# A change to a kernel

A Trainium2 kernel in raw Bass. Each change is traced through the code before it is run; then its result is given, and at the end why.

## The inputs

The reference program's inputs, by name, type and shape:

~~~text
x: float32 [3125, 256]
src: int32 [50000]
dst: int32 [50000]
edge_attr_64: float32 [50000, 64]
L0_gnn_W1: float32 [256, 256]
L0_gnn_b1: float32 [256]
L0_gnn_W2: float32 [256, 256]
L0_gnn_b2: float32 [256]
L0_gnn_W3: float32 [256, 256]
L0_gnn_b3: float32 [256]
L1_gnn_Wv: float32 [256, 256]
L1_gnn_bv: float32 [256]
L1_gnn_wq: float32 [256]
L1_gnn_bq: float32 []
L1_gnn_wk: float32 [256]
L1_gnn_bk: float32 []
L2_gnn_eps: float32 []
L2_gnn_ee_w1: float32 [64, 256]
L2_gnn_ee_b1: float32 [256]
L2_gnn_ee_w2: float32 [256, 256]
L2_gnn_ee_b2: float32 [256]
L2_gnn_w1: float32 [256, 1024]
L2_gnn_b1: float32 [1024]
L2_gnn_g1: float32 [1024]
L2_gnn_be1: float32 [1024]
L2_gnn_w2: float32 [1024, 1024]
L2_gnn_b2: float32 [1024]
L2_gnn_g2: float32 [1024]
L2_gnn_be2: float32 [1024]
L2_gnn_w3: float32 [1024, 256]
L2_gnn_b3: float32 [256]
L2_gnn_bn_g: float32 [256]
L2_gnn_bn_b: float32 [256]
L3_gnn_W1: float32 [256, 256]
L3_gnn_a1_src: float32 [256]
L3_gnn_a1_dst: float32 [256]
L3_gnn_b1: float32 [256]
L3_gnn_W2: float32 [256, 256]
L3_gnn_a2_src: float32 [256]
L3_gnn_a2_dst: float32 [256]
L3_gnn_b2: float32 [256]
~~~

## The kernel

This version passes the check below. Parts that the changes do not touch are left out, as marked.

~~~python
import numpy as np
from contextlib import ExitStack
import concourse.bass as bass
from concourse import mybir
F32 = mybir.dt.float32
# ... lines 6 to 11 stand in the diff
N, D, E, EDIM, HID = 3125, 256, 50000, 64, 1024
P = 125
NB = N // P
NPAIR = E // (2 * P)
PAD = 128
LO = 2048.0
BIG = 1e30
LN_EPS = 1e-5
SLOPE = 0.2
# ... lines 21 to 26 stand in the diff
def sb_of(nc, ctx):
    return lambda name, shape, dt: ctx.enter_context(nc.sbuf_tensor(name, shape, dt))
def sem_of(nc, ctx):
    def sem(name):
        TAKEN.append(nc.alloc_semaphore(name))
        return TAKEN[-1]
    return sem
def recycle(nc):
    nc.clear_and_free_semaphores(TAKEN)
    TAKEN.clear()
# ... lines 37 to 43 stand in the diff
        pairs_i = sb("pairs_i", [H, 2, 2 * P], I32)
        pairs = sb("pairs", [H, 2, 2 * P], F32)
        ext = sb("ext", [H, 4], F32)
        diag = sb("diag", [H, 4, H], F32)
# ... lines 48 to 81 stand in the diff
                pool.memset(k.ident[:], 0.0)
                pool.drain()
                pool.affine_select(out=k.ident[:], in_=k.ident[:], compare_op=ALU.not_equal, fill=1.0, base=0,
                                   pattern=[[-1, 128]], channel_multiplier=1)
# ... lines 86 to 93 stand in the diff
                dve.tensor_reduce(ext[:, 0:2], pairs[:], AX.X, ALU.min)
                dve.tensor_reduce(ext[:, 2:4], pairs[:], AX.X, ALU.max)
                dve.wait_ge(s_tab, 1)
                dve.tensor_copy(k.ident16[:], k.ident[0:P, 0:P])
                dve.drain()
# ... lines 99 to 121 stand in the diff
                for s in range(4):
# ... lines 123 to 221 stand in the diff
                    pool.sem_inc(s_seen, 1)
# ... lines 223 to 240 stand in the diff
                dve.drain()
                dve.tensor_tensor(w_in[0:EDIM, 0, :], w_in[0:EDIM, 0, :], w_hi[0:EDIM], ALU.subtract)
                dve.tensor_copy(w_low[EDIM:128], w_in[EDIM:128, 1, :])
                dve.drain()
                dve.tensor_scalar(w_low[0:EDIM], w_in[0:EDIM, 0, :], LO, None, ALU.mult)
                dve.tensor_tensor(w_in[B_LO:B_LO + 1, 1, :], w_in[B_LO:B_LO + 1, 1, :], w_low[B_LO:B_LO + 1], ALU.subtract)
                dve.drain()
                dve.tensor_scalar(w_low[B_LO:B_LO + 1], w_in[B_LO:B_LO + 1, 1, :], LO, None, ALU.mult)
                dve.drain().then_inc(s_set, 1)
# ... lines 250 to 298 stand in the diff
                act.preload_act_table(ACT.Relu)
                act.wait_ge(s_set, 2)
# ... lines 301 to 361 stand in the diff
                        if bank == 4 or bank == 6:
# ... lines 363 to 385 stand in the diff
    with eng.Fori(1, NG) as it:
        for i in range(GB):
            step(it * GB + i, i)
    for i in range(tail):
        step(NB + i, i)
def at(s, lag, first=0):
# ... lines 392 to 401 left out
def stage_first_split(nc, k, ring, parts):
    with ExitStack() as ctx:
        sb, sem = sb_of(nc, ctx), sem_of(nc, ctx)
        g = sb("first_g", [P, NB, D], F32)
        s_deg, s_root, s_g, s_hi = sem("f_deg"), sem("f_root"), sem("f_g"), sem("f_hi")
        with nc.Block() as block:
# ... lines 408 to 412 left out
            def _(act):
                act.wait_ge(s_deg, 1)
                act.activation(k.dinv[:], k.deg1[:], ACT.Sqrt).then_inc(s_root, 1)
                for n, (src, out) in enumerate(zip(groups_of(g), groups_of(parts))):
                    act.wait_ge(s_g, n + 1)
                    act.mul(out[:, :, 0:D], src, 1.0 / LO).then_inc(s_hi, 1)
            @block.vector
            def _(dve):
                dve.tensor_scalar(k.deg1[:], k.deg[:], 1.0, None, ALU.add).then_inc(s_deg, 1)
# ... lines 422 to 426 left out
                for n in range(NG + 1):
                    if n < NG:
                        scale = k.dinv_lo[:, n * GB:(n + 1) * GB].unsqueeze(2).to_broadcast([P, GB, D])
                        dve.tensor_tensor(groups_of(g)[n], groups_of(k.xs)[n], scale, ALU.mult).then_inc(s_g, 1)
# ... lines 431 to 445 left out
        self.passes = 0
# ... lines 447 to 449 left out
def stage_aggregate(nc, k, name, ring, last_pass, parts, finish, w, bias, out_parts=None, rb1=None, eps=None):
    gin = finish == "gin"
    with ExitStack() as ctx:
        sb0, sem0 = sb_of(nc, ctx), sem_of(nc, ctx)
        sb = lambda n, s, d: sb0(f"{name}_{n}", s, d)
        sem = lambda n: sem0(f"{name}_{n}")
        a_ring = ring.tile
        before = ring.passes * NG * 16
# ... lines 458 to 465 left out
        s_w, s_agg, s_zlo, s_z, s_tr, s_zt, s_y, s_post = (sem(x) for x in (
# ... lines 467 to 478 left out
        with nc.Block() as block:
            @block.sync
            def _(sp):
                sp.dma_start(wt[:], w.rearrange("(h p) n -> p h n", h=2)).then_inc(s_w, 16)
                sp.dma_start(brow[:], row_bcast(bias, P, D)).then_inc(s_w, 16)
                if gin:
                    sp.dma_start(rb1row[:], row_bcast(rb1, P, D)).then_inc(s_w, 16)
                    sp.dma_start(eps1[:], row_bcast(eps, P, 1)).then_inc(s_w, 16)
# ... lines 487 to 502 left out
            def _(pe):
                pe.wait_ge(s_w, 16 * nw)
                def step(s, i, it=None):
                    if at(s, 0):
                        pe.wait_ge(ring.loaded[i], before + 16 if it is None else it * 16 + (before + 16))
                        bank = BANK3[i]
# ... lines 509 to 522 left out
                    if at(s, 2):
# ... lines 524 to 527 left out
                        for h in range(2):
                            mm = pe.matmul(ps_y, zt[:, j, h, :], wt[:, h, :], start=(h == 0), stop=(h == 1))
# ... lines 530 to 619 left out
        sb = lambda n, s, d: sb0(f"{name}_{n}", s, d)
        sem = lambda n: sem0(f"{name}_{n}")
# ... lines 622 to 626 left out
        base = sb("base", [P, 2], F32)
        shift = sb("shift", [P, NB], F32)
# ... lines 629 to 631 left out
        s_w, s_x, s_tr, s_xt, s_y, s_h, s_var, s_root, s_wt, s_shift, s_q, s_seen = (sem(x) for x in (
            "w", "x", "tr", "xt", "y", "h", "var", "root", "wt", "shift", "q", "seen"))
# ... lines 634 to 764 left out
        sem = lambda n: sem_of(nc, ctx)(f"{name}_{n}")
        g = sb_of(nc, ctx)(f"{name}_g", [P, 2, GB, D], F32)
        s_var, s_root, s_x, s_g, s_hi, s_lo = (sem(x) for x in ("var", "root", "x", "g", "hi", "lo"))
# ... lines 768 to 803 left out
        sb = lambda n, s, d: sb0(f"{name}_{n}", s, d)
        sem = lambda n: sem0(f"{name}_{n}")
# ... lines 806 to 821 left out
        s_w, s_qmax, s_tr, s_diag, s_bc, s_r, s_e, s_x, s_p, s_pv, s_out, s_set = (sem(v) for v in (
            "w", "qmax", "tr", "diag", "bc", "r", "e", "x", "p", "pv", "out", "set"))
# ... lines 824 to 828 left out
        def chunk(tile, c):
            return tile[0:P, c // GB, :, (c % GB) * P:(c % GB + 1) * P]
# ... lines 831 to 850 left out
                def body(g, last_mask):
                    for n in range(NG):
                        if not last_mask:
                            sp.wait_ge(s_max, g * NB + (NB + GB * (n + 1) + 1))
                            sp.dma_start(masks[:, n], piece(k.m_dram, g + 2, n)).then_inc(s_mask[n], 16)
                        sp.wait_ge(s_p, g * NB + GB * (n + 1))
                        sp.dma_start(counts[:, n], piece(k.a_dram, g + 1, n)).then_inc(s_cnt[n], 16)
# ... lines 858 to 868 left out
                def body(g, first, last):
                    act.wait_ge(s_bc, g + 1)
                    if not first:
                        act.wait_ge(s_e, g * NB)
                    for r in range(2):
                        many, one = spread(r)
                        act.copy(rrow[:, r, 0:4, :], many)
                        act.copy(rrow[:, r, 4, :], one)
                    act.drain().then_inc(s_r, 1)
                    for c in range(NB):
                        if not (first and c < E_SLOTS):
                            act.wait_ge(s_x, g * NB + (c - E_SLOTS + 1))
                        m = e_slot(c)
                        act.activation(e[:, m, 0, :], rrow[:, 0].rearrange("p j n -> p (j n)"), ACT.Exp,
                                       bias=k.q[:, c:c + 1])
                        act.activation(e[:, m, 1, :], rrow[:, 1].rearrange("p j n -> p (j n)"), ACT.Exp,
                                       bias=k.q_slope[:, c:c + 1]).then_inc(s_e, 1)
                        if c == 2 and not first and finish == "relu":
                            relus(g - 1)
# ... lines 888 to 952 left out
                def body(g, first, last):
                    for c in range(NB):
                        dve.wait_ge(s_e, g * NB + (c + 1))
                        m = e_slot(c)
                        if c == 0 and not first:
                            dve.wait_ge(s_p, g * NB)
                        if c >= 2:
                            dve.wait_ge(s_p, g * NB + (c - 1))
                        dve.tensor_tensor(x[:, c % 2].rearrange("p j n -> p (j n)"), e[:, m, 0, :], e[:, m, 1, :],
                                          ALU.max).then_inc(s_x, 1)
                        if not last:
                            for n in maxima(c):
                                greatest(g + 1, n)
                        if c % GB == 0:
                            dve.wait_ge(s_cnt[c // GB], g * 16 + 16)
                        if not (first and c < P_SLOTS):
                            dve.wait_ge(s_pv, g * NB + (c - P_SLOTS + 1))
                        if c == 1 and not first:
                            take(g - 1)
                        dve.wait_ge(s_x, g * NB + (c + 1))
                        dve.scalar_tensor_tensor(p[:, p_slot(c)], x[:, c % 2], 1.0, chunk(counts, c), ALU.min,
                                                 ALU.mult).then_inc(s_p, 1)
                        if 2 <= c < 2 + GB and not first:
                            settle(g - 1, c - 2)
                        if c == AHEAD - 1 and not last:
                            dve.drain().then_inc(s_qmax, 1)
                        if c == AHEAD + 2 and not last:
                            limits(g + 1)
# ... lines 981 to 1004 left out
                def body(g, first, last):
                    for c in range(NB):
                        pe.wait_ge(s_p, g * NB + (c + 1))
                        for j in range(GB):
                            if c == 0 and not first:
                                pe.wait_ge(s_out, (g - 1) * GB + (j + 1))
                            mm = pe.matmul(k.ps[0:P, j, 0:D + 1], p[:, p_slot(c), j, :], k.h[:, c, :],
                                           start=(c == 0), stop=(c == NB - 1))
                        mm.then_inc(s_pv, 1)
                        if c == AHEAD and not last:
                            turn(g + 1)
                        if c == AHEAD + 2 and not last:
                            rows(g + 1)
# ... lines 1018 to 1020 left out
def stage_mlp(nc, k, w):
    KH = HID // 128
    US, WS = 16.0, 64.0
    W2_SLOTS = 4
    with ExitStack() as ctx:
        sb, sem = sb_of(nc, ctx), sem_of(nc, ctx)
# ... lines 1027 to 1031 left out
        rows = sb("m_rows", [P, 2, HID], F32)
# ... lines 1033 to 1046 left out
        s_w, s_in, s_tr0, s_ht = sem("m_w"), sem("m_in"), sem("m_tr0"), sem("m_ht")
# ... lines 1048 to 1055 left out
        s_win = [sem(f"m_win{n}") for n in range(W2_SLOTS)]
# ... lines 1057 to 1067 left out
        with nc.Block() as block:
# ... lines 1069 to 1185 left out
            def _(act):
# ... lines 1187 to 1197 left out
                def turned(l, b, high=False):
                    for c in range(KH):
                        if c % 4 == 0:
                            act.wait_ge(s_tr[l], b * 2 + (c // 4 + 1))
                        act.activation(ut_hi[:, c, :] if high else ut[:, l, c, :], ps_u[:, c // 4, c % 4, :], ACT.Relu,
                                       bias=cols[:, 2 * l + 1, c:c + 1],
                                       scale=cols[:, 2 * l, c:c + 1]).then_inc(s_uhi if high else s_ut[l], 1)
# ... lines 1205 to 1212 left out
                def part(b, begin, end):
# ... lines 1214 to 1238 left out
            def _(dve):
                def scales(l, b):
                    dve.bn_aggr(mv[:, l, :], st[:, l] if l < 2 else st3[:])
                    dve.drain()
                    dve.tensor_scalar(rs[:, l, 0:1], mv[:, l, 1:2], LN_EPS, None, ALU.add).then_inc(s_var[l], 1)
# ... lines 1244 to 1246 left out
                def add_bias(l, b, halves, begin=False):
# ... lines 1248 to 1254 left out
                    part = slice(halves[0] * 512, (halves[-1] + 1) * 512)
                    dve.scalar_tensor_tensor(u[:, l, part].rearrange("p (m n) -> p m n", m=many),
# ... lines 1257 to 1259 left out
                                             ALU.add).then_inc(s_read[l], 1)
# ... lines 1261 to 1268 left out
                def bring(b, begin=False):
                    if not begin:
                        dve.wait_ge(s_tr0, b)
                    dve.tensor_scalar(hin[:], blk(k.y, b), 1.0, None, ALU.mult).then_inc(s_in, 1)
                def out(b):
                    dve.wait_ge(s_mm[2], b + 1)
                    dve.tensor_tensor(r3[:], ps_3, rows3[:, 0, :], ALU.add).then_inc(s_read[2], 1)
# ... lines 1276 to 1291 left out
                def low(b):
                    for m in range(2):
                        half = slice(m * 4, (m + 1) * 4)
                        dve.wait_ge(s_ut[0], b * KH + 4 * (m + 1))
                        dve.tensor_tensor(ut_lo[:, half], ut[:, 0, half], ut_hi[:, half],
                                          ALU.subtract).then_inc(s_ulo, 1)
                def before():
                    bring(0, begin=True)
                    dve.wait_ge(s_w, 16 * 9)
# ... lines 1301 to 1304 left out
                    for c in range(KH):
                        dve.wait_ge(s_whi, c + 1)
                        dve.scalar_tensor_tensor(w2_lo[:, c], w2_in[:, c % W2_SLOTS], WS, w2_hi[:, c], ALU.mult,
                                                 ALU.subtract).then_inc(s_wlo, 1)
                def part(b, begin, end):
# ... lines 1310 to 1325 left out
def stage_last(nc, k, out):
    with ExitStack() as ctx:
        sem = sem_of(nc, ctx)
        s_var, s_root, s_norm, s_store = sem("o_var"), sem("o_root"), sem("o_norm"), sem("o_store")
        rows = out.rearrange("(b p) d -> p b d", p=P)
        with nc.Block() as block:
# ... lines 1332 to 1343 left out
            def _(sp):
                for n in range(NG):
                    sp.wait_ge(s_norm, n + 1)
                    sp.dma_start(rows[:, n * GB:(n + 1) * GB], groups_of(k.xs)[n]).then_inc(s_store, 16)
                sp.wait_ge(s_store, 16 * NG)
def program(nc, ins, outs):
    TAKEN.clear()
    with ExitStack() as ctx:
        sb = sb_of(nc, ctx)
        k = Core()
# ... lines 1354 to 1376 stand in the diff
            ring = Ring(nc, gcn, "a_ring")
            stage_first_split(nc, k, ring, pa)
            stage_aggregate(nc, k, "g1", ring, False, pa, "gcn", ins["W1T"], ins["L0_gnn_b1"], out_parts=pb)
            stage_aggregate(nc, k, "g2", ring, False, pb, "gcn", ins["W2T"], ins["L0_gnn_b2"], out_parts=pa)
# ... lines 1381 to 1415 left out
def kernel(**inputs):
# ... lines 1417 to 1425 left out
    ins = {n: nc.dram_tensor("in_" + n, v.shape, mybir.dt.from_np(v.dtype), kind="ExternalInput").ap()
# ... lines 1427 to 1431 left out
~~~

## The check

Each version is built for the chip and then run in the instruction-level simulator with its race detector on. The run must end, and the outputs must be finite and agree with the reference within bounds. A version can fail by a data race, a semaphore race, a deadlock, NaN or inf, wrong values, a read of memory that it has not written, or a refusal by the build. The simulator fills memory that was never written with NaN and refuses most reads of bytes that still belong to an earlier tile. The race detector takes semaphore waits and drains, with what follows from them, as order. Queue order serves between TensorE's matmuls and transposes, except in the row-tile case below; on another engine it does not order a compute instruction's write after an earlier compute instruction's read, whatever the distance. It also counts as data races, when nothing orders them, two engines on one PSUM bank and 32-partition quadrant, reads included; two matmuls from different row tiles of one tiling mode into one bank and quadrant; and two Pool instructions in which different Q7 cores both read or both write the same 16 partitions, the cores being counted from each operand's start partition. A wait on an engine's compute instruction covers its earlier compute instructions. Most reads of SBUF or PSUM bytes last written under another tensor's name are refused, padding included.

## Change 1, to the kernel above

~~~diff
--- before.py
+++ after.py
@@ -6,6 +6,7 @@
 F16 = mybir.dt.float16
 BF16 = mybir.dt.bfloat16
 I32 = mybir.dt.int32
+U16 = mybir.dt.uint16
 ALU = mybir.AluOpType
 ACT = mybir.ActivationFunctionType
 AX = mybir.AxisListType
@@ -21,6 +22,9 @@
 GB = 5
 NG = NB // GB
 CENTER = 1562
+W, ROW, PASSES = 42, 126, 3
+KEY, FIRST_HIGH = 2600, 13
+MID, MAGIC, LOT = 62, 1.5 * 2 ** 23, 10
 TAKEN = []
 class Core:
     pass
@@ -37,7 +41,7 @@
     nc.all_engine_barrier()
 def row_bcast(vec, parts, n):
     return bass.AP(vec.tensor, vec.offset, [[0, parts], [1, n]])
-def stage_windows(nc, k, dst):
+def stage_windows(nc, k, dst, srcT, dstT):
     with ExitStack() as ctx:
         sb, sem = sb_of(nc, ctx), sem_of(nc, ctx)
         H = NPAIR // 2
@@ -48,34 +52,56 @@
         ones = sb("ones_w", [H, NB], F32)
         blk_lo = sb("blk_lo", [NB, 1], F32)
         blk_hi = sb("blk_hi", [NB, 1], F32)
+        blk_end = sb("blk_end", [NB, 1], F32)
         pair_id = sb("pair_id", [NB, 2, H], F32)
         meets = sb("meets", [NB, 2, H], F32)
+        begin = sb("begin", [NB, 2, H], F32)
+        end = sb("end", [NB, 2, H], F32)
         cand = sb("cand", [NB, 2, 2, H], F32)
-        lohi = sb("lohi", [NB, 2], F32)
-        lohi_i = sb("lohi_i", [NB, 2], I32)
-        s_in, s_tab, s_diag, s_row, s_win, s_out = (sem(x) for x in (
-            "w_in", "w_tables", "w_diag", "w_rows", "w_windows", "w_out"))
+        wide = sb("wide", [NB, 1], F32)
+        fits = sb("fits", [NB, 1], F32)
+        lohi = sb("lohi", [NB, 3], F32)
+        lohi_i = sb("lohi_i", [NB, 3], I32)
+        place_i = sb("place_i", [NB, H, 2], I32)
+        base = sb("base_w", [NB, H, 2], F32)
+        ids_i = sb("ids_i", [P, 2, 2 * NPAIR], I32)
+        src_f = sb("src_f", [P, 2 * NPAIR], F32)
+        high = sb("src_high", [P, 2 * NPAIR], F32)
+        low = sb("src_low", [P, 2 * NPAIR], F16)
+        cut = sb("dst_cut", [P, 2, 2 * NPAIR], F32)
+        lo_iota = sb("lo_iota", [P, PAD], F16)
+        s_in, s_tab, s_diag, s_row, s_win, s_out, s_ids = (sem(x) for x in (
+            "w_in", "w_tables", "w_diag", "w_rows", "w_windows", "w_out", "w_ids"))
         rows = k.ps[0:NB, 0, 0:4 * H].rearrange("p (s h) -> p s h", s=4)
         with nc.Block() as block:
             @block.sync
             def _(sp):
                 sp.dma_start(pairs_i[:], dst.rearrange("(p a e) -> p a e", a=2, e=2 * P)).then_inc(s_in, 16)
+                sp.dma_start(ids_i[:, 0], srcT).then_inc(s_ids, 16)
+                sp.dma_start(ids_i[:, 1], dstT).then_inc(s_ids, 16)
                 sp.wait_ge(s_win, 1)
                 sp.dma_start(k.windows_dram, lohi_i[:]).then_inc(s_out, 16)
-                sp.wait_ge(s_out, 16)
-                sp.dma_start(k.windows[:, 0:2 * NB], k.windows_dram.rearrange("b s -> (b s)")[None, :]).then_inc(s_out, 16)
-                sp.wait_ge(s_out, 32)
+                sp.dma_start(k.place_dram, place_i[:].rearrange("b h a -> b (h a)")).then_inc(s_out, 16)
+                sp.dma_start(k.base_dram, base[:].rearrange("b h a -> b (h a)")).then_inc(s_out, 16)
+                sp.wait_ge(s_out, 48)
+                sp.dma_start(k.windows[:, 0:3 * NB], k.windows_dram.rearrange("b s -> (b s)")[None, :]).then_inc(s_out, 16)
+                for b in range(2):
+                    sp.dma_start(k.place[:, b, :], k.place_dram[b:b + 1]).then_inc(s_out, 16)
+                    sp.dma_start(k.base[:, b, :], row_bcast(k.base_dram[b], P, NPAIR)).then_inc(s_out, 16)
+                sp.wait_ge(s_out, 48 + 5 * 16)
             @block.gpsimd
             def _(pool):
-                pool.memset(k.src_iota[:], 9999.0)
-                pool.drain()
-                pool.iota(k.src_iota[:, :, 0:P], pattern=[[P, NB], [1, P]], base=-CENTER, channel_multiplier=0,
+                pool.iota(k.t_iota[:], pattern=[[KEY, NB], [1, W]], base=0, channel_multiplier=0,
+                          allow_small_or_imprecise_dtypes=True)
+                pool.iota(lo_iota[:], pattern=[[1, PAD]], base=-MID, channel_multiplier=0,
                           allow_small_or_imprecise_dtypes=True)
                 pool.iota(k.dst_iota[:], pattern=[[1, P]], base=0, channel_multiplier=0,
                           allow_small_or_imprecise_dtypes=True)
                 pool.iota(blk_lo[:], pattern=[[0, 1]], base=0, channel_multiplier=P,
                           allow_small_or_imprecise_dtypes=True)
                 pool.iota(blk_hi[:], pattern=[[0, 1]], base=P, channel_multiplier=P,
+                          allow_small_or_imprecise_dtypes=True)
+                pool.iota(blk_end[:], pattern=[[0, 1]], base=P - 1, channel_multiplier=P,
                           allow_small_or_imprecise_dtypes=True)
                 pool.iota(pair_id[:], pattern=[[1, 2], [2, H]], base=1, channel_multiplier=0,
                           allow_small_or_imprecise_dtypes=True)
@@ -86,8 +112,13 @@
                 pool.drain().then_inc(s_tab, 1)
             @block.vector
             def _(dve):
+                def low_ones(tiles):
+                    for n in tiles:
+                        part = slice(n * LOT, (n + 1) * LOT)
+                        dve.tensor_tensor(k.lo_hot[:, part, :], lo_iota[:].unsqueeze(1).to_broadcast([P, LOT, PAD]),
+                                          low[:, part].unsqueeze(2).to_broadcast([P, LOT, PAD]), ALU.is_equal)
                 dve.memset(ones[:], 1.0)
-                dve.memset(k.windows[:, 2 * NB:], 0)
+                dve.memset(k.windows[:, 3 * NB:], 0)
                 dve.wait_ge(s_in, 16)
                 dve.tensor_copy(pairs[:], pairs_i[:])
                 dve.drain()
@@ -99,23 +130,48 @@
                 for s in range(4):
                     dve.tensor_scalar(diag[:, s, :], k.ident[0:H, 0:H], ext[:, s:s + 1], None, ALU.mult)
                 dve.drain().then_inc(s_diag, 1)
+                dve.wait_ge(s_ids, 32)
+                dve.tensor_scalar(src_f[:], ids_i[:, 0], float(-MID), None, ALU.add)
+                dve.tensor_scalar(k.dst_f[:], ids_i[:, 1], float(-CENTER), None, ALU.add)
+                dve.tensor_scalar(cut[:, 0], ids_i[:, 1], 2000.0, None, ALU.min)
+                dve.tensor_scalar(cut[:, 1], ids_i[:, 1], 1000.0, None, ALU.max)
+                dve.drain()
+                dve.tensor_scalar(high[:], src_f[:], 1.0 / P, MAGIC, ALU.mult, ALU.add)
+                dve.drain()
+                dve.tensor_scalar(high[:], high[:], MAGIC, None, ALU.subtract)
+                dve.drain()
+                dve.scalar_tensor_tensor(low[:], high[:], float(-P), src_f[:], ALU.mult, ALU.add)
+                for n in range(2):
+                    dve.scalar_tensor_tensor(k.key[:, n], high[:], float(KEY), cut[:, n], ALU.mult, ALU.add)
+                dve.drain()
                 dve.wait_ge(s_row, 1)
                 dve.tensor_scalar(meets[:], rows[:, 2:4, :], blk_lo[:, 0:1], None, ALU.is_ge)
+                dve.tensor_scalar(begin[:], rows[:, 0:2, :], blk_lo[:, 0:1], blk_lo[:, 0:1], ALU.max, ALU.subtract)
+                dve.tensor_scalar(end[:], rows[:, 2:4, :], blk_end[:, 0:1], blk_lo[:, 0:1], ALU.min, ALU.subtract)
                 dve.drain()
                 dve.scalar_tensor_tensor(meets[:], rows[:, 0:2, :], blk_hi[:, 0:1], meets[:], ALU.is_lt, ALU.mult)
+                dve.scalar_tensor_tensor(end[:], end[:], 0.5 - W, begin[:], ALU.add, ALU.is_gt)
                 dve.drain()
                 dve.scalar_tensor_tensor(cand[:, 0], pair_id[:], float(NPAIR + 1), meets[:], ALU.subtract, ALU.mult)
                 dve.tensor_tensor(cand[:, 1], pair_id[:], meets[:], ALU.mult)
+                dve.tensor_tensor(end[:], end[:], meets[:], ALU.mult)
                 dve.drain()
                 dve.tensor_reduce(lohi[:, 0:1], cand[:, 0], AX.XY, ALU.min)
                 dve.tensor_reduce(lohi[:, 1:2], cand[:, 1], AX.XY, ALU.max)
+                dve.tensor_reduce(wide[:], end[:], AX.XY, ALU.max)
                 dve.drain()
                 dve.tensor_scalar(lohi[:, 0:1], lohi[:, 0:1], float(NPAIR), float(NPAIR - 1), ALU.add, ALU.min)
+                dve.tensor_scalar(fits[:], wide[:], -1.0, 1.0, ALU.mult, ALU.add)
+                dve.tensor_scalar(lohi[:, 2:3], wide[:], float(PASSES - 1), 1.0, ALU.mult, ALU.add)
                 dve.drain()
                 dve.scalar_tensor_tensor(lohi[:, 1:2], lohi[:, 0:1], 1.0, lohi[:, 1:2], ALU.add, ALU.max)
+                dve.tensor_scalar(begin[:], begin[:], float(ROW - W), fits[:, 0:1], ALU.min, ALU.mult)
                 dve.drain()
                 dve.tensor_copy(lohi_i[:], lohi[:])
+                dve.tensor_copy(place_i[:].rearrange("b h a -> b a h"), begin[:])
+                dve.tensor_scalar(base[:].rearrange("b h a -> b a h"), begin[:], blk_lo[:, 0:1], None, ALU.add)
                 dve.drain().then_inc(s_win, 1)
+                low_ones(range(2 * NPAIR // LOT))
             @block.tensor
             def _(pe):
                 pe.wait_ge(s_diag, 1)
@@ -123,99 +179,104 @@
                     mm = pe.matmul(rows[:, s, :], ones[:, :], diag[:, s, :], start=(s == 0), stop=True,
                                    skip_group_check=True)
                 mm.then_inc(s_row, 1)
-def stage_edges(nc, k, srcT, dstT, eaT, ee_w1, ee_b1, x):
+def stage_edges(nc, k, eaT, ee_w1, ee_b1, x):
     SCALE = 16.0
     B_HI, B_LO = EDIM, 96
     with ExitStack() as ctx:
         sb, sem = sb_of(nc, ctx), sem_of(nc, ctx)
-        ids_i = sb("ids_i", [P, 2, 2 * NPAIR], I32)
-        src_f = sb("src_f", [P, 2 * NPAIR], F32)
-        dst_f = sb("dst_f", [P, 2 * NPAIR], F32)
+        dst_row = sb("dst_row", [P, P], F16)
         dst_blk = sb("dst_blk", [P, P], F16)
-        src_hot = sb("src_hot", [P, 2, NB, PAD], F16)
-        dst_hot = sb("dst_hot", [P, 2, P], F16)
-        sum_hot = sb("sum_hot", [P, 2, P], F16)
+        marks = sb("marks", [P, 2, 2, NB, W], F16)
+        dst_hot = sb("dst_hot", [P, 2, 2, P], F16)
         ea = sb("ea", [128, 2, 2 * P], F32)
-        f_hilo = sb("f_hilo", [128, 2, P], F16)
-        f_low = sb("f_low", [B_LO + 1, 2, P], F16)
+        f_hilo = sb("f_hilo", [128, 2, 2, P], F16)
+        f_low = sb("f_low", [B_LO + 1, 2, 2, P], F16)
         w_in = sb("w_in_e", [128, 2, D], F32)
         w_hi = sb("w_hi_e", [128, D], F16)
         w_low = sb("w_low_e", [128, D], F16)
-        r_hi = sb("r_hi", [P, 2, D + 1], F16)
-        r_lo = sb("r_lo", [P, 2, D], F16)
+        r_hi = sb("r_hi", [P, 2, 2, D + 1], F16)
+        r_lo = sb("r_lo", [P, 2, 2, D], F16)
         zero = sb("zero_e", [P, 512], F16)
         a_out = sb("a_out", [128, N], F16)
         m_out = sb("m_out", [128, N], BF16)
         e_out = sb("e_out", [P, D], F32)
-        s_ids, s_w, s_set, s_store, s_mstore = (sem(x) for x in ("e_ids", "e_w", "e_set", "e_store", "e_mstore"))
-        s_ea, s_fhi, s_flo, s_mlp, s_rhi, s_rlo, s_hot, s_acc, s_out_a, s_out_v, s_free, s_masks, s_mfree = (sem(x) for x in (
-            "e_ea", "e_fhi", "e_flo", "e_mlp", "e_rhi", "e_rlo", "e_hot", "e_acc", "e_out_a", "e_out_v", "e_free", "e_masks",
-            "e_mfree"))
-        s_used = [sem("e_used0"), sem("e_used1")]
-        s_sumhot = sem("e_sumhot")
+        s_w, s_set, s_store, s_mstore = (sem(x) for x in ("e_w", "e_set", "e_store", "e_mstore"))
+        s_ea, s_fhi, s_flo, s_mlp, s_rhi, s_rlo, s_marks, s_used, s_acc, s_out_a, s_out_v, s_free, s_masks, s_mfree = (
+            sem(x) for x in ("e_ea", "e_fhi", "e_flo", "e_mlp", "e_rhi", "e_rlo", "e_marks", "e_used", "e_acc", "e_out_a",
+                             "e_out_v", "e_free", "e_masks", "e_mfree"))
+        s_table = sem("e_table")
         s_seen, s_ready = sem("e_seen"), sem("e_ready")
         s_x = sem("e_x")
         mlp = k.ps[0:P, 7, :].rearrange("p (i f) -> p i f", i=2)
         esum = k.ps[0:P, 6, 128:128 + D + 1]
-        def chunk(c):
-            return k.ps[:, c // 4, (c % 4) * P:(c % 4 + 1) * P]
         def next_window(eng, regs, b):
             for n, reg in enumerate(regs):
-                eng.reg_load(reg, k.windows[0:1, 2 * b + n:2 * b + n + 1] if isinstance(b, int)
-                             else k.windows[0:1, bass.ds(b * 2 + n, 1)])
+                eng.reg_load(reg, k.windows[0:1, 3 * b + n:3 * b + n + 1] if isinstance(b, int)
+                             else k.windows[0:1, bass.ds(b * 3 + n, 1)])
         def window_regs(eng, name):
-            regs = [eng.alloc_register(f"{name}_window_{n}") for n in ("lo", "hi")]
+            regs = [eng.alloc_register(f"{name}_window_{n}") for n in ("lo", "hi", "passes")]
             next_window(eng, regs, 0)
             return regs
         def window(eng, regs, b):
             lo = eng.snap(regs[0], min_val=0, max_val=NPAIR - 1)
             hi = eng.snap(regs[1], min_val=1, max_val=NPAIR)
+            passes = eng.snap(regs[2], min_val=1, max_val=PASSES)
             next_window(eng, regs, b + 1)
-            return lo, hi
+            return lo, hi, passes
         def slot_of(tile, t):
             return tile[:, bass.ds(t % 2, 1)].rearrange("p a (i e) -> p (a i) e", i=2)
+        def pair_of(tile, t):
+            return tile[:, bass.ds(t % 2, 1)].rearrange("p a i e -> p (a i) e")
+        def one_of(tile, t, i):
+            return tile[:, bass.ds(t % 2, 1), i, :].rearrange("p a e -> p (a e)")
+        def marks_of(t, i):
+            return marks[:, bass.ds(t % 2, 1), i].rearrange("p a c n -> p (a c) n")
         def dram(t, b):
             return t[b] if isinstance(b, int) else t[bass.ds(b, 1)].rearrange("a p n -> (a p) n")
+        def table_row(tile, b):
+            return tile[:, b % 2, :] if isinstance(b, int) else tile[:, bass.ds(b % 2, 1), :].rearrange("p a n -> p (a n)")
         with nc.Block() as block:
             @block.sync
             def _(sp):
-                sp.dma_start(ids_i[:, 0], srcT).then_inc(s_ids, 16)
-                sp.dma_start(ids_i[:, 1], dstT).then_inc(s_ids, 16)
                 for half in range(2):
                     sp.dma_start(w_in[half * EDIM:(half + 1) * EDIM, 0, :], ee_w1).then_inc(s_w, 16)
                 sp.wait_ge(s_set, 1)
                 for row in (B_HI, B_LO):
                     sp.dma_start(w_in[row:row + 1, 1, :], ee_b1[None, :]).then_inc(s_w, 16)
-                sp.dma_start(k.xs[:], x.rearrange("(b p) d -> p b d", p=P)).then_inc(s_x, 16)
                 regs = window_regs(sp, "sp")
                 done = sp.alloc_register("sp_pairs")
                 sp.reg_mov(done, 0)
+                def bring(first):
+                    t = sp.snap(done)
+                    sp.wait_ge(s_flo, t + 1)
+                    sp.wait_ge(s_fhi, t * 2 + 2)
+                    sp.wait_ge(s_ea, t * 16 + 16)
+                    sp.dma_start(ea[:, bass.ds(t % 2, 1)].rearrange("p a e -> p (a e)"),
+                                 eaT[:, bass.ds(first, 2 * P)]).then_inc(s_ea, 16)
+                    sp.reg_add(done, done, 1)
                 with sp.Fori(0, NB) as b:
-                    lo, hi = window(sp, regs, b)
-                    with sp.Fori(lo, hi) as j:
-                        t = sp.snap(done)
-                        sp.wait_ge(s_flo, t + 1)
-                        sp.wait_ge(s_fhi, t * 2 + 2)
-                        sp.wait_ge(s_ea, t * 16 + 16)
-                        sp.dma_start(ea[:, bass.ds(t % 2, 1)].rearrange("p a e -> p (a e)"),
-                                     eaT[:, bass.ds(j * (2 * P), 2 * P)]).then_inc(s_ea, 16)
-                        sp.reg_add(done, done, 1)
+                    lo, hi, passes = window(sp, regs, b)
+                    with sp.Fori(0, passes):
+                        with sp.Fori(lo, hi) as j:
+                            bring(j * (2 * P))
+                with sp.Fori(0, 2) as n:
+                    bring(n * (2 * P))
                 t = sp.snap(done)
-                sp.wait_ge(s_flo, t + 1)
-                sp.wait_ge(s_fhi, t * 2 + 2)
                 sp.wait_ge(s_ea, t * 16 + 16)
-                sp.dma_start(ea[:, bass.ds(t % 2, 1)].rearrange("p a e -> p (a e)"), eaT[:, 0:2 * P]).then_inc(s_ea, 16)
-                sp.wait_ge(s_ea, t * 16 + 32)
                 sp.sem_inc(s_seen, 1)
-                sp.wait_ge(s_x, 16)
             @block.gpsimd
             def _(pool):
-                with pool.Fori(0, NB) as b:
+                pool.dma_start(k.xs[:], x.rearrange("(b p) d -> p b d", p=P)).then_inc(s_x, 16)
+                def body(b, more):
                     pool.wait_ge(s_out_a, b * 2 + 4)
                     pool.wait_ge(s_out_v, b * 2 + 4)
                     pool.sem_inc(s_seen, 1)
                     pool.dma_start(dram(k.a_dram, b), a_out[:]).then_inc(s_store, 16)
                     pool.dma_start(dram(k.e_dram, b), e_out[:]).then_inc(s_store, 16)
+                    if more:
+                        pool.dma_start(table_row(k.place, b), k.place_dram[bass.ds(b + 2, 1)]).then_inc(s_table, 16)
+                        pool.dma_start(table_row(k.base, b), k.base_dram[bass.ds(b + 2, 1)].to_broadcast([P, NPAIR])
+                                       ).then_inc(s_table, 16)
                     pool.wait_ge(s_store, b * 32 + 32)
                     pool.sem_inc(s_free, 1)
                     pool.wait_ge(s_masks, b + 1)
@@ -223,18 +284,20 @@
                     pool.dma_start(dram(k.m_dram, b), m_out[:]).then_inc(s_mstore, 16)
                     pool.wait_ge(s_mstore, b * 16 + 16)
                     pool.sem_inc(s_mfree, 1)
+                with pool.Fori(0, NB - 2) as b:
+                    body(b, True)
+                for b in range(NB - 2, NB):
+                    body(b, False)
+                pool.wait_ge(s_x, 16)
             @block.vector
             def _(dve):
                 dve.memset(w_in[EDIM:128, 1, :], 0.0)
                 dve.drain().then_inc(s_set, 1)
                 dve.memset(zero[:], 0.0)
-                dve.memset(r_hi[:, :, D:D + 1], 1.0)
+                dve.memset(r_hi[:, :, :, D:D + 1], 1.0)
                 dve.memset(f_low[B_HI:B_LO], 1.0)
                 dve.memset(f_low[B_LO:B_LO + 1], 1.0 / LO)
-                dve.tensor_scalar(dst_blk[:], k.dst_iota[0:P], float(-CENTER), None, ALU.add)
-                dve.wait_ge(s_ids, 32)
-                dve.tensor_scalar(src_f[:], ids_i[:, 0], float(-CENTER), None, ALU.add)
-                dve.tensor_scalar(dst_f[:], ids_i[:, 1], float(-CENTER), None, ALU.add)
+                dve.tensor_scalar(dst_row[:], k.dst_iota[0:P], float(-CENTER), None, ALU.add)
                 dve.wait_ge(s_w, 64)
                 dve.tensor_copy(w_hi[:], w_in[:, 0, :])
                 dve.tensor_scalar(w_in[EDIM:128, 1, :], w_in[EDIM:128, 1, :], SCALE, None, ALU.mult)
@@ -250,49 +313,61 @@
                 regs = window_regs(dve, "dve")
                 done = dve.alloc_register("dve_pairs")
                 dve.reg_mov(done, 0)
-                def low_features(t):
-                    dve.wait_ge(s_fhi, t * 2 + 6)
-                    dve.scalar_tensor_tensor(f_hilo[EDIM:128], slot_of(ea[EDIM:128], t), SCALE, f_hilo[EDIM:128], ALU.mult,
-                                             ALU.subtract).then_inc(s_flo, 1)
+                def low_features(t, n):
+                    dve.wait_ge(s_fhi, t * 2 + (6 + 2 * n))
+                    dve.scalar_tensor_tensor(pair_of(f_hilo[EDIM:128], t + n), slot_of(ea[EDIM:128], t + n), SCALE,
+                                             pair_of(f_hilo[EDIM:128], t + n), ALU.mult, ALU.subtract).then_inc(s_flo, 1)
                 def masks(b):
                     dve.wait_ge(s_out_a, b * 2 + 4)
                     dve.wait_ge(s_out_v, b * 2 + 4)
                     dve.wait_ge(s_mfree, b + 1)
                     dve.tensor_scalar(m_out[:], a_out[:], 0.0, -BIG, ALU.is_equal, ALU.mult)
                     dve.drain().then_inc(s_masks, 1)
-                def body(b, first=False):
-                    lo, hi = window(dve, regs, b)
-                    with dve.Fori(lo, hi) as j:
-                        t = dve.snap(done)
-                        for i in range(2):
-                            dve.wait_ge(s_used[i], t + 1)
-                            dve.wait_ge(s_sumhot, t + 1)
-                            dve.tensor_scalar(dst_hot[:, i, :], dst_blk[:], dst_f[:, bass.ds(j * 2 + i, 1)], None, ALU.is_equal)
-                            dve.tensor_scalar(src_hot[:, i], k.src_iota[0:P], src_f[:, bass.ds(j * 2 + i, 1)], None,
-                                              ALU.is_equal).then_inc(s_hot, 1)
-                        dve.wait_ge(s_rhi, t + 1)
-                        dve.scalar_tensor_tensor(r_lo[:], mlp[:], 0.0, r_hi[:, :, 0:D], ALU.max,
-                                                 ALU.subtract).then_inc(s_rlo, 1)
-                        dve.wait_ge(s_hot, t * 2 + 2)
-                        dve.tensor_scalar(sum_hot[:], dst_hot[:], 1.0, None, ALU.mult).then_inc(s_sumhot, 1)
-                        dve.reg_add(done, done, 1)
-                        low_features(dve.snap(done))
-                    dve.tensor_scalar(dst_blk[:], dst_blk[:], float(P), None, ALU.add)
-                    dve.drain()
-                    if not first:
+                def body(b, half):
+                    lo, hi, passes = window(dve, regs, b)
+                    dve.tensor_scalar(dst_blk[:], dst_row[:], 1.0, None, ALU.mult)
+                    dve.tensor_scalar(dst_row[:], dst_row[:], float(P), None, ALU.add)
+                    if half != "begin":
+                        dve.wait_ge(s_table, b * 32)
+                    dve.drain()
+                    with dve.Fori(0, passes):
+                        with dve.Fori(lo, hi) as j:
+                            t = dve.snap(done)
+                            base = table_row(k.base, b)[:, bass.ds(j, 1)]
+                            dve.wait_ge(s_used, t + 1)
+                            dve.wait_ge(s_acc, t + 1)
+                            for i in range(2):
+                                dve.tensor_scalar(one_of(dst_hot, t, i), dst_blk[:], k.dst_f[:, bass.ds(j * 2 + i, 1)], None,
+                                                  ALU.is_equal)
+                                dve.tensor_scalar(marks_of(t, i), k.t_iota[:], base,
+                                                  k.key[:, int(half == "high"), bass.ds(j * 2 + i, 1)], ALU.add,
+                                                  ALU.is_equal).then_inc(s_marks, 1)
+                            dve.wait_ge(s_rhi, t + 1)
+                            dve.scalar_tensor_tensor(pair_of(r_lo, t), mlp[:], 0.0, pair_of(r_hi, t)[:, :, 0:D], ALU.max,
+                                                     ALU.subtract).then_inc(s_rlo, 1)
+                            low_features(t, 2)
+                            dve.reg_add(done, done, 1)
+                        dve.tensor_scalar(dst_blk[:], dst_blk[:], 4000.0, None, ALU.add)
+                        dve.tensor_scalar(table_row(k.base, b), table_row(k.base, b), float(W), None, ALU.add)
+                        dve.drain()
+                    if half != "begin":
                         masks(b - 1)
                     dve.wait_ge(s_free, b + 1)
                     t = dve.snap(done)
-                    dve.wait_ge(s_acc, t * 2 + 2)
-                    dve.tensor_copy(a_out[:, 16 * P:24 * P].rearrange("p (k n) -> p k n", k=2),
-                                    k.ps[:, 4:6, 0:4 * P]).then_inc(s_out_v, 1)
-                    dve.tensor_copy(a_out[:, 24 * P:], chunk(24))
+                    dve.wait_ge(s_acc, t + 2)
+                    dve.tensor_copy(a_out[:, 16 * P:24 * P].rearrange("p (k c n) -> p k c n", k=2, c=4),
+                                    k.ps[:, 4:6, 0:4 * ROW].rearrange("p k (c n) -> p k c n", c=4)[:, :, :, 0:P]
+                                    ).then_inc(s_out_v, 1)
+                    dve.tensor_copy(a_out[:, 24 * P:], k.ps[:, 6, 0:P])
                     dve.tensor_copy(col(k.deg, b), esum[:, D:D + 1])
                     dve.tensor_scalar(e_out[:], esum[:, 0:D], 1.0 / SCALE, None, ALU.mult).then_inc(s_out_v, 1)
-                low_features(dve.snap(done))
-                body(0, first=True)
-                with dve.Fori(1, NB) as b:
-                    body(b)
+                for n in range(2):
+                    low_features(dve.snap(done), n)
+                body(0, "begin")
+                with dve.Fori(1, FIRST_HIGH) as b:
+                    body(b, "low")
+                with dve.Fori(FIRST_HIGH, NB) as b:
+                    body(b, "high")
                 masks(NB - 1)
             @block.scalar
             def _(act):
@@ -301,61 +376,66 @@
                 regs = window_regs(act, "act")
                 done = act.alloc_register("act_pairs")
                 act.reg_mov(done, 0)
-                def high_features(t):
-                    act.wait_ge(s_mlp, t * 2 + 2)
-                    act.wait_ge(s_ea, t * 16 + 32)
+                def high_features(t, n):
+                    if n == 2:
+                        act.wait_ge(s_mlp, t + 2)
+                    act.wait_ge(s_ea, t * 16 + (32 + 16 * n))
                     act.sem_inc(s_ready, 1)
-                    act.activation(f_hilo[:], slot_of(ea, t), ACT.Copy, scale=SCALE).then_inc(s_fhi, 1)
-                    act.activation(f_low[0:EDIM], slot_of(ea[0:EDIM], t), ACT.Copy, scale=SCALE / LO).then_inc(s_fhi, 1)
+                    act.activation(pair_of(f_hilo, t + n), slot_of(ea, t + n), ACT.Copy, scale=SCALE).then_inc(s_fhi, 1)
+                    act.activation(pair_of(f_low[0:EDIM], t + n), slot_of(ea[0:EDIM], t + n), ACT.Copy,
+                                   scale=SCALE / LO).then_inc(s_fhi, 1)
                 def body(b, first=False):
-                    lo, hi = window(act, regs, b)
-                    with act.Fori(lo, hi) as j:
-                        t = act.snap(done)
-                        act.wait_ge(s_acc, t * 2 + 2)
-                        act.wait_ge(s_mlp, t * 2 + 4)
-                        act.activation(r_hi[:, :, 0:D], mlp[:], ACT.Relu).then_inc(s_rhi, 1)
-                        act.reg_add(done, done, 1)
-                        high_features(act.snap(done))
+                    lo, hi, passes = window(act, regs, b)
+                    with act.Fori(0, passes):
+                        with act.Fori(lo, hi) as j:
+                            t = act.snap(done)
+                            act.wait_ge(s_acc, t + 1)
+                            act.wait_ge(s_mlp, t + 2)
+                            act.activation(pair_of(r_hi, t)[:, :, 0:D], mlp[:], ACT.Relu).then_inc(s_rhi, 1)
+                            high_features(t, 2)
+                            act.reg_add(done, done, 1)
                     if not first:
                         act.wait_ge(s_masks, b)
                     act.wait_ge(s_free, b + 1)
                     t = act.snap(done)
-                    act.wait_ge(s_acc, t * 2 + 2)
+                    act.wait_ge(s_acc, t + 2)
                     for m in range(2):
-                        act.copy(a_out[:, 8 * m * P:8 * (m + 1) * P].rearrange("p (k n) -> p k n", k=2),
-                                 k.ps[:, 2 * m:2 * m + 2, 0:4 * P]).then_inc(s_out_a, 1)
-                high_features(act.snap(done))
+                        act.copy(a_out[:, 8 * m * P:8 * (m + 1) * P].rearrange("p (k c n) -> p k c n", k=2, c=4),
+                                 k.ps[:, 2 * m:2 * m + 2, 0:4 * ROW].rearrange("p k (c n) -> p k c n", c=4)[:, :, :, 0:P]
+                                 ).then_inc(s_out_a, 1)
+                for n in range(2):
+                    high_features(act.snap(done), n)
                 body(0, first=True)
                 with act.Fori(1, NB) as b:
                     body(b)
             @block.tensor
             def _(pe):
-                pe.sem_inc(s_mlp, 2)
+                pe.sem_inc(s_mlp, 1)
+                pe.sem_inc(s_used, 2)
                 pe.sem_inc(s_acc, 2)
                 pe.sem_inc(s_out_a, 2)
                 pe.sem_inc(s_out_v, 2)
                 pe.sem_inc(s_flo, 2)
                 pe.sem_inc(s_ea, 16)
-                pe.sem_inc(s_sumhot, 1)
                 pe.sem_inc(s_fhi, 4)
                 pe.sem_inc(s_free, 1)
                 pe.sem_inc(s_mfree, 1)
-                pe.sem_inc(s_used[0], 1)
-                pe.sem_inc(s_used[1], 1)
                 pe.wait_ge(s_set, 2)
                 regs = window_regs(pe, "pe")
                 done = pe.alloc_register("pe_pairs")
                 pe.reg_mov(done, 0)
-                def edge_mlp(t):
-                    pe.wait_ge(s_flo, t + 3)
+                place_reg = pe.alloc_register("pe_place")
+                shift = pe.alloc_register("pe_shift")
+                def edge_mlp(t, n):
+                    pe.wait_ge(s_flo, t + (3 + n))
                     for i in range(2):
-                        pe.matmul(mlp[:, i], f_hilo[:, i, :], w_hi[:], start=True, stop=False,
+                        pe.matmul(mlp[:, i], one_of(f_hilo, t + n, i), w_hi[:], start=True, stop=False,
                                   skip_group_check=True)
-                        pe.matmul(mlp[:, i], f_low[:, i, :], w_low[0:B_LO + 1], start=False, stop=True,
-                                  skip_group_check=True).then_inc(s_mlp, 1)
-                edge_mlp(pe.snap(done))
-                with pe.Fori(0, NB) as b:
-                    lo, hi = window(pe, regs, b)
+                        mm = pe.matmul(mlp[:, i], one_of(f_low, t + n, i), w_low[0:B_LO + 1], start=False, stop=True,
+                                       skip_group_check=True)
+                    mm.then_inc(s_mlp, 1)
+                def body(b, begin=False):
+                    lo, hi, passes = window(pe, regs, b)
                     for bank in range(7):
                         if bank == 0 or bank == 2:
                             pe.wait_ge(s_out_a, b * 2 + (1 + bank // 2))
@@ -363,23 +443,38 @@
                             pe.wait_ge(s_out_v, b * 2 + (bank // 2 - 1))
                         pe.matmul(k.ps[:, bank, :], zero[:, 0:128], zero[:], start=True, stop=True,
                                   skip_group_check=True)
-                    with pe.Fori(lo, hi) as j:
-                        t = pe.snap(done)
-                        for i in range(2):
-                            pe.wait_ge(s_hot, t * 2 + (i + 1))
-                            for c in range(NB):
-                                mm = pe.matmul(chunk(c), src_hot[:, i, c, :], dst_hot[:, i, :], start=False, stop=False,
-                                               skip_group_check=True)
-                            mm.then_inc(s_used[i], 1)
-                        pe.wait_ge(s_rlo, t + 1)
-                        pe.wait_ge(s_sumhot, t + 2)
-                        for i in range(2):
-                            pe.matmul(esum, sum_hot[:, i, :], r_hi[:, i, :], start=False, stop=False,
-                                      skip_group_check=True)
-                            pe.matmul(esum[:, 0:D], sum_hot[:, i, :], r_lo[:, i, :], start=False, stop=False,
-                                      skip_group_check=True).then_inc(s_acc, 1)
-                        pe.reg_add(done, done, 1)
-                        edge_mlp(pe.snap(done))
+                    if not begin:
+                        pe.wait_ge(s_table, b * 32)
+                    pe.reg_mov(shift, 0)
+                    with pe.Fori(0, passes):
+                        with pe.Fori(lo, hi) as j:
+                            t = pe.snap(done)
+                            pe.reg_load(place_reg, table_row(k.place, b)[:, bass.ds(j, 1)])
+                            pe.reg_add(place_reg, place_reg, shift)
+                            place = pe.snap(place_reg, min_val=0, max_val=ROW - W)
+                            for i in range(2):
+                                pe.wait_ge(s_marks, t * 2 + (i + 1))
+                                hot = k.lo_hot[:, bass.ds(j * 2 + i, 1), :].rearrange("p a n -> p (a n)")
+                                for bank in range(7):
+                                    c0, c1 = 4 * bank, min(4 * bank + 4, NB)
+                                    out = k.ps[:, bank, 0:(c1 - c0) * ROW].rearrange("p (c n) -> p c n", n=ROW)
+                                    mm = pe.matmul(out[:, :, bass.ds(place, W)], hot, marks_of(t, i)[:, c0:c1, :], start=False,
+                                                   stop=False, skip_group_check=True)
+                            mm.then_inc(s_used, 1)
+                            pe.wait_ge(s_rlo, t + 1)
+                            edge_mlp(t, 1)
+                            for i in range(2):
+                                pe.matmul(esum, one_of(dst_hot, t, i), one_of(r_hi, t, i), start=False, stop=False,
+                                          skip_group_check=True)
+                                mm = pe.matmul(esum[:, 0:D], one_of(dst_hot, t, i), one_of(r_lo, t, i), start=False,
+                                               stop=False, skip_group_check=True)
+                            mm.then_inc(s_acc, 1)
+                            pe.reg_add(done, done, 1)
+                        pe.reg_add(shift, shift, W)
+                edge_mlp(pe.snap(done), 0)
+                body(0, begin=True)
+                with pe.Fori(1, NB) as b:
+                    body(b)
 def in_steps(eng, step, tail):
     for i in range(GB):
         step(i, i)
@@ -1354,23 +1449,29 @@
         k.ps = ctx.enter_context(nc.psum_tensor("ps", [128, 8, 512], F32))
         k.ident = sb("ident", [128, 128], F32)
         k.ident16 = sb("ident16", [P, P], F16)
-        k.windows = sb("windows", [1, 2 * (NB + 1)], I32)
+        k.windows = sb("windows", [1, 3 * (NB + 1)], I32)
         k.deg, k.deg1, k.dinv, k.dinv_lo, k.rstd, k.mean, k.q, k.kk, k.q_slope = (sb(v, [P, NB], F32) for v in (
             "deg", "deg1", "dinv", "dinv_lo", "rstd", "mean", "q", "kk", "q_slope"))
         k.xs = sb("xs", [P, NB, D], F32)
         k.stats = sb("stats", [P, NB, 6], F32)
         k.mv = sb("mv", [P, NB, 2], F32)
-        k.windows_dram = nc.dram_tensor("windows_dram", (NB, 2), I32).ap()
+        k.windows_dram = nc.dram_tensor("windows_dram", (NB, 3), I32).ap()
+        k.place_dram = nc.dram_tensor("place_dram", (NB, NPAIR), I32).ap()
+        k.base_dram = nc.dram_tensor("base_dram", (NB, NPAIR), F32).ap()
         k.a_dram = nc.dram_tensor("a_dram", (NB, 128, N), F16).ap()
         k.m_dram = nc.dram_tensor("m_dram", (NB, 128, N), BF16).ap()
         k.e_dram = nc.dram_tensor("e_dram", (NB, P, D), F32).ap()
         with ExitStack() as early:
             sbe = sb_of(nc, early)
-            k.src_iota = sbe("src_iota", [128, NB, PAD], F16)
+            k.lo_hot = sbe("lo_hot", [P, 2 * NPAIR, PAD], F16)
+            k.t_iota = sbe("t_iota", [P, NB, W], U16)
+            k.key = sbe("key", [P, 2, 2 * NPAIR], F32)
+            k.dst_f = sbe("dst_f", [P, 2 * NPAIR], F32)
             k.dst_iota = sbe("dst_iota", [128, P], F32)
-            stage_windows(nc, k, ins["dst"])
-            stage_edges(nc, k, ins["srcT"], ins["dstT"], ins["eaT"], ins["L2_gnn_ee_w1"],
-                        ins["L2_gnn_ee_b1"], ins["x"])
+            k.place = sbe("place", [1, 2, NPAIR], I32)
+            k.base = sbe("base", [P, 2, NPAIR], F32)
+            stage_windows(nc, k, ins["dst"], ins["srcT"], ins["dstT"])
+            stage_edges(nc, k, ins["eaT"], ins["L2_gnn_ee_w1"], ins["L2_gnn_ee_b1"], ins["x"])
         with ExitStack() as gcn:
             sbg = sb_of(nc, gcn)
             pa, pb = sbg("parts_a", [P, NB, 2 * D], F16), sbg("parts_b", [P, NB, 2 * D], F16)
~~~

### Trace

1. The diff, hunk by hunk.
 - Constants: U16, W=42, ROW=126, PASSES=3, KEY=2600, FIRST_HIGH=13, MID, MAGIC, LOT=10.
 - `stage_windows`: takes ids; new `blk_end`, `begin`, `end`, `wide`, `fits`, `place_i`, `base`, `ids_i`, `high`, `low`, `cut`, `lo_iota`; semaphore `s_ids`; `lohi` three wide; new DRAM `place_dram`, `base_dram`; `low_ones` fills `k.lo_hot`.
 - `stage_edges` set-up: `marks`, `dst_row`, double-slotted `dst_hot`, `f_hilo`, `f_low`, `r_hi`, `r_lo`; `s_marks`, single `s_used`, `s_table`; three window registers.
 - sync: `bring`, per-pass loops, two closing brings. gpsimd: loads `xs`, refills the two-slot `k.place` and `k.base` tables.
 - vector, scalar, tensor: pass loops, lookahead of two, banks 0 to 6 at row pitch 126, waits on `s_table`.
 - `program`: `k.windows` [1, 78], new early tensors.

2. Space. `lo_hot` is 400*128*2 = 102400 bytes. The other early tensors add about 10.6 KB, `xs` 25600, and the edge stage about 36 KB. The printed sum is near 175 KB against roughly 208 KiB usable, so there is wide room among the printed tensors.

3. Do the one-hot keys pick the right elements? `src - 62` lies in -62..3062; times 1/125 it lies in -0.496..24.496, and adding MAGIC rounds it to 0..24. `low` is then -62..62, exact in F16, matching `lo_iota` indices 0..124. The largest key is 24*2600+3124 = 65524; `t_iota` peaks at 62400+41 = 62441, which fits U16. For b<13, `base + w` is at most 1500+125 = 1625, with `cut` in 0..2000. For b>=13, `base + w` is 1625..3125, with `cut` in 1000..3124. Differences stay below 2600 in size, so no alias to another source block occurs, and the clipped values 2000 and 1000 lie outside the ranges. Values hold.

4. Do placements stay in a row? A pair fits when `end - begin` <= 41; `begin` is clipped to 84, and 84+41 = 125 < 126. If any pair of the block is too wide, `fits` is 0, `begin` is 0, passes is 3, and the shifts are 0, 42, 84. Four rows take 504 of 512 columns; bank 6 uses 0..125, below `esum` at 128. Column 125 is dropped by `[:, :, :, 0:P]`. Later passes add 4000 to `dst_blk`, giving at least 2438, beyond any `dst_f` (at most 1562), so `esum` is not doubled.

5. Windows stage transfers: three stores give `s_out` 48, then one load plus two of each table is 5*16, and the wait is 48+80 = 128. The tables for blocks 0 and 1 are written under their own names. `ids_i` is read after `s_ids` 32. `lo_iota` is written before the Pool drain that raises `s_tab`, and vector waits for `s_tab` before `low_ones`. These close.

6. Feature lookahead. `s_ea` starts at 16; bring t waits `t*16 + 16`. Scalar's prologue waits 32 and 48, then trip 0 waits 64, the third bring. That bring waits `s_flo` >= 3 and `s_fhi` >= 6, which the prologue supplies. Tensor's prologue waits `s_flo` 3; trip t waits t+4, reached by the features of t+1. Scalar overwrites the `f_hilo` slot of t after `s_mlp` >= t+2, which is `edge_mlp` of t. Brings number the trips plus two, matching the consumers.

7. Slot reuse inside a trip. `s_used` starts at 2 and the wait is t+1, so the matmuls of t-2 are done before `marks` slot t%2 is rewritten. `s_acc` has the same form and guards `dst_hot`, `r_hi` and `r_lo`. `mlp` in bank 7 is rewritten after `pe.wait_ge(s_rlo, t + 1)`, and vector had itself waited for `s_rhi`; both readers are covered. At block end, `s_acc >= t + 2` covers all t trips, hence the accumulators.

8. Table refill. Pool's `body(b, True)` first waits `s_out_a` and `s_out_v` at 2b+4. Both start at 2 and gain 2 per block, so block b is finished. It then writes row b+2 into slot b%2. The slot is free, since the register loads of tensor and the `+ W` writes of vector for block b come before those counts. Reuse is ordered.

9. Do the refill counts match the waits? Increments: two DMAs of 16 under `if more:`, run by `with pool.Fori(0, NB - 2) as b:`, so b = 0..22, 23 trips. `for b in range(NB - 2, NB): body(b, False)` adds none. The total is 23*32 = 736. The `pe.sem_inc` list at tensor's start holds no `s_table`, and no other line raises it.
 Waits: vector and tensor both use `wait_ge(s_table, b * 32)` for b >= 1.
 - b=1: needs 32, given by Pool body 0 after block 0. Met, though it is the row for block 2.
 - b=2: needs 64, given by body 1 after block 1. Met.
 - b=12: needs 384, given by body 11. Met.
 - b=23: needs 736, given by body 22. Met, and this is the last increment.
 - b=24: needs 768. The semaphore stays at 736.

10. Could the last trip avoid that wait? Vector reaches b=24 in `with dve.Fori(FIRST_HIGH, NB)` with half "high", so the `half != "begin"` branch emits the wait. Tensor reaches it in `with pe.Fori(1, NB)` with `begin=False`. The upper bound is exclusive, since 25 blocks run as 0..24, so b=24 does run. The row for block 24 needs only (24-1)*32 = 736, so the wait asks for one refill more than exists. The pool, vector and tensor bodies of the edge stage are fully printed, so no left-out line can add to the semaphore.

11. Consequence. Tensor stops before the trips of block 24, so `s_used` and `s_acc` no longer advance. Vector stops at the same threshold. Scalar waits on `s_acc` or `s_mlp`, and Pool in `body(24, False)` waits for `s_out_a` 52. Nothing can raise `s_table`. The stage never ends.

12. Remaining places. The last window prefetch reads `k.windows` columns 75..77, set by the memset from `3 * NB`. The matmul output at `bass.ds(place, W)` stays in one bank, F16 against F16, with 128 output partitions. PSUM reads at pitch 126 are legal for vector and scalar. Nothing here fails before block 24.

13. Weighing. The value, slot and space questions close. The `s_table` threshold at the last block, 768 against a total of 736, is unmet on every schedule and independent of data. The forecast is a hang in the edge stage at block 24; a build refusal of some dynamic operand is the small remaining doubt.

Verdict before the run: it deadlocks (chance of passing: 3 in 100).

### Result

The version failed with a data race.

~~~text
RaceCondition: Single-core race (core 0)
WRITE(base) without proper synchronization with prior op READ(base) which is DVE instruction #339, but this WRITE is only synchronized with DVE instructions through #334.
Prior Instruction I-569 : DVE TensorScalarPtr out=[dt.float16@marks_set:R[DVE_tmp_567][[4200, 125], [1, 1050]]] in=[dt.uint16@t_iota_set:[[1050, 125], [1, 1050]], dt.float32@base_set:R[DVE_tmp_546][[400, 125], [1, 1]], dt.float32@key_set:R[DVE_tmp_570][[800, 125], [1, 1]]] op0=AluOpType.add reverse0=False op1=AluOpType.is_equal reverse1=False apply_transpose=False is_tensor_scalar_addr=False is_scalar_tensor_tensor=False is_tensor_tensor_scan=False negate_second_output=False  update:S[e_marks]++1
Current Instruction I-612 : DVE TensorScalarPtr out=[dt.float32@base_set:[[400, 125], [1, 200]]] in=[dt.float32@base_set:[[400, 125], [1, 200]], 42] op0=AluOpType.add reverse0=False op1=AluOpType.bypass reverse1=False apply_transpose=False is_tensor_scalar_addr=False is_scalar_tensor_tensor=False is_tensor_tensor_scan=False negate_second_output=False 
~~~

## Trying a fix

The message names two DVE instructions. #339 (I-569) fills `marks` and reads a [125, 1] scalar of `base`; I-612 adds 42, which is `W`, over all 200 columns of that row. DVE is covered only through #334. The change's in-place `table_row(k.base, b)` update follows the pair loop, and the last trip's waits cover earlier trips, not its own reads. Queue order does not order a write after an earlier read.

A repair must complete those reads before either update; one drain ahead of the `dst_blk` and `base` updates does so once per pass. The `dst_row` update follows a read of `dst_row` too, and gets one as well.

Step 9's shortage also remains: block 24 waits for 768, while refills give 736. Pool has to post the missing 32 after block 23.

~~~diff
--- before.py
+++ after.py
@@ -278,4 +278,6 @@
                         pool.dma_start(table_row(k.base, b), k.base_dram[bass.ds(b + 2, 1)].to_broadcast([P, NPAIR])
                                        ).then_inc(s_table, 16)
+                    else:
+                        pool.sem_inc(s_table, 32)
                     pool.wait_ge(s_store, b * 32 + 32)
                     pool.sem_inc(s_free, 1)
@@ -327,4 +329,5 @@
                     lo, hi, passes = window(dve, regs, b)
                     dve.tensor_scalar(dst_blk[:], dst_row[:], 1.0, None, ALU.mult)
+                    dve.drain()
                     dve.tensor_scalar(dst_row[:], dst_row[:], float(P), None, ALU.add)
                     if half != "begin":
@@ -348,4 +351,5 @@
                             low_features(t, 2)
                             dve.reg_add(done, done, 1)
+                        dve.drain()
                         dve.tensor_scalar(dst_blk[:], dst_blk[:], 4000.0, None, ALU.add)
                         dve.tensor_scalar(table_row(k.base, b), table_row(k.base, b), float(W), None, ALU.add)
~~~

The drains put every `base`, `dst_blk` and `dst_row` read before its update. Pool's two static bodies now raise `s_table` to 768 and then 800, so block 24 can start; the first increment follows block 23, whose waits counted all 736. With the threshold kept at `b * 32`, each later refill comes after that wait. No space is added. The main doubt is a further fault that the early race hid. Chance of passing: 80 in 100.

The patched version stopped with an error in the simulator.

~~~text
RuntimeError: Attempt to update semaphore #125 e_table but it's being used by a software dma
~~~

### A second try, on top of the first

The first data race no longer shows, but the first patch fell short elsewhere. The message names `e_table`, the semaphore `s_table`, as used by a software DMA. Pool raises it with the refill DMAs, and the patch added `pool.sem_inc(s_table, 32)`, an engine update that the simulator refuses on such a semaphore.

The need for 32 more counts stands: bodies 0 to 22 give 736, and block 24 waits for 768. They have to come from Pool DMAs. A last DMA pair in body 23 keeps all thresholds. It can copy row 24 into slot 1, whose last reads belong to block 23, already finished then; block 24 reads slot 0.

~~~diff
--- before.py
+++ after.py
@@ -278,6 +278,8 @@
                         pool.dma_start(table_row(k.base, b), k.base_dram[bass.ds(b + 2, 1)].to_broadcast([P, NPAIR])
                                        ).then_inc(s_table, 16)
-                    else:
-                        pool.sem_inc(s_table, 32)
+                    elif b == NB - 2:
+                        pool.dma_start(table_row(k.place, b), k.place_dram[NB - 1:NB]).then_inc(s_table, 16)
+                        pool.dma_start(table_row(k.base, b), row_bcast(k.base_dram[NB - 1], P, NPAIR)
+                                       ).then_inc(s_table, 16)
                     pool.wait_ge(s_store, b * 32 + 32)
                     pool.sem_inc(s_free, 1)
~~~

Every increment of `s_table` now comes from a Pool DMA, 24 pairs or 768 in all, which is the wait of block 24. The added pair is issued after `s_out_a` and `s_out_v` show block 23 finished, and both waits for 768 cover its completion. Its source forms and static table slices already stand in the windows stage. No space is added; the remaining risk is a race or a value fault later in the run that the stop hid. Chance of passing: 82 in 100.

The patched version passed the check.

The patched version passes, but it was not run on a chip. The drain before the pass-end updates cures the reported race. It costs Vector one wait for idle per pass. The extra DMA pair supplies the 768 that block 24 waits for, at the price of a repeated copy of row 24. Leaving out that block's wait was another place to mend: the waits of block 23 for 736 already cover the refill of row 24, so the 32 counts did not have to be posted. The need of the `dst_row` drain is not proven.

## Why change 1 failed

The deciding rule is the check's: outside TensorE, queue order does not order a compute instruction's write after an earlier compute instruction's read. Before the change each trip held `dve.wait_ge(s_hot, t * 2 + 2)`, which covered that trip's reads before `dst_blk` was rewritten, and no table was updated in place.

The second rule is the simulator's: an engine may not raise with `sem_inc` a semaphore that is being used by a software DMA.

Harm on a chip is unclear. The Trainium skill's PSUM page calls VectorE's queue strict FIFO, and its Vector page measures stale read-after-write; this case is a write after a read, and it was not run on a chip.

The trace in hindsight. The pass-end update got no ordering test. Step 4 used "Later passes add 4000 to `dst_blk`" for values only, and step 8 mentioned "the `+ W` writes" only against Pool's refill. Step 7 tested slots against other engines, so Vector's own reads of `base` were never tested against the update. Step 12's "Nothing here fails before block 24" is false: the update already runs after block 0's first pass. Step 13's claim that the slot questions close is false for the same reason.

The counts of steps 9 and 10 are correct. Step 11 misplaces Pool: `masks(23)` runs in Vector's body of block 24, behind the `s_table` wait, so Pool would stop in `body(23, False)` at `pool.wait_ge(s_masks, b + 1)` and never reach `body(24, False)`. The earlier race masked that hang, and no run showed it. The patched version lacks it, since Pool's body of block 23 now issues a DMA pair too.

The `dst_blk` update, one line before the reported write, and the `dst_row` rewrite right after its read lack the same order by the check's rule, but the message names neither. Why the detector reports neither is unsettled. The patched version has a drain before both.

To carry over. When a change makes an engine other than TensorE overwrite what that engine read before, as an in-place update at the end of a Vector loop does, trace whether a drain or wait covers the last trip's reads, scalar-pointer operands included. An unmet semaphore at the last block does not excuse skipping orderings met in the first.
